# A change to a kernel

A Trainium2 kernel in raw Bass. Each change is traced through the code before it is run; then its result is given, and at the end why.

## The inputs

From the reference program:

~~~python
kernel_name = 'mk_gnn_ffn_d2_gnn_r8_4e0767'
~~~

The reference program's inputs, by name, type and shape:

~~~text
x: float32 [1250, 512]
src: int32 [20000]
dst: int32 [20000]
edge_attr_4: float32 [20000, 4]
edge_attr_8: float32 [20000, 8]
edge_weight: float32 [20000]
L0_gnn_weight: float32 [512, 512]
L0_gnn_bias: float32 [512]
L0_ffn_ln1_g: float32 [512]
L0_ffn_ln1_b: float32 [512]
L0_ffn_wq: float32 [512, 512]
L0_ffn_wk: float32 [512, 512]
L0_ffn_wv: float32 [512, 512]
L0_ffn_wo: float32 [512, 512]
L0_ffn_ln2_g: float32 [512]
L0_ffn_ln2_b: float32 [512]
L0_ffn_wr: float32 [512, 64]
L0_ffn_w1: float32 [64, 512, 256]
L0_ffn_b1: float32 [64, 256]
L0_ffn_w2: float32 [64, 256, 512]
L0_ffn_b2: float32 [64, 512]
L1_gnn_W_up0: float32 [128, 128]
L1_gnn_W_up1: float32 [128, 128]
L1_gnn_W_mlp1: float32 [8, 64]
L1_gnn_W_mlp2: float32 [64, 64]
L1_gnn_W_mlp3: float32 [64, 64]
L1_gnn_W_mlp4: float32 [64, 512]
L1_gnn_W_out0: float32 [256, 128]
L1_gnn_W_out1: float32 [256, 128]
L1_ffn_router_w1: float32 [128, 512]
L1_ffn_router_b1: float32 [128]
L1_ffn_router_w2: float32 [8, 128]
L1_ffn_router_b2: float32 [8]
L1_ffn_norm_s_w: float32 [512]
L1_ffn_norm_s_b: float32 [512]
L1_ffn_norm_t_w: float32 [512]
L1_ffn_norm_t_b: float32 [512]
L1_ffn_sp_in_w: float32 [4, 1536, 512]
L1_ffn_sp_in_b: float32 [4, 1536]
L1_ffn_sp_out_w: float32 [4, 512, 512]
L1_ffn_sp_out_b: float32 [4, 512]
L1_ffn_tq_w: float32 [4, 512, 512]
L1_ffn_tq_b: float32 [4, 512]
L1_ffn_tk_w: float32 [4, 512, 512]
L1_ffn_tk_b: float32 [4, 512]
L1_ffn_tv_w: float32 [4, 512, 512]
L1_ffn_tv_b: float32 [4, 512]
L1_ffn_tp_w: float32 [4, 512, 512]
L1_ffn_tp_b: float32 [4, 512]
L1_ffn_cross_in_w: float32 [1536, 512]
L1_ffn_cross_in_b: float32 [1536]
L1_ffn_cross_out_w: float32 [512, 512]
L1_ffn_cross_out_b: float32 [512]
L1_ffn_norm_mlp_w: float32 [512]
L1_ffn_norm_mlp_b: float32 [512]
L1_ffn_mlp_w1: float32 [2048, 512]
L1_ffn_mlp_b1: float32 [2048]
L1_ffn_mlp_w2: float32 [512, 2048]
L1_ffn_mlp_b2: float32 [512]
~~~

## The kernel

This version passes the check below. Parts that the changes do not touch are left out, as marked.

~~~python
from contextlib import ExitStack, contextmanager
import numpy as np
import concourse.bass as bass
from concourse import mybir
F32 = mybir.dt.float32
BF16 = mybir.dt.bfloat16
I32 = mybir.dt.int32
U32 = mybir.dt.uint32
ALU = mybir.AluOpType
ACT = mybir.ActivationFunctionType
AX = mybir.AxisListType.X
N = 1250
D = 512
TN = 125
NT = N // TN
# ... lines 16 to 27 left out
HEADS = 8
HD = D // HEADS
EXPERTS = 64
# ... lines 31 to 36 left out
COLS = [slice(0, 512), slice(512, 1024), slice(1024, N)]
PCOL = {}
_at = 0
for _n, _w in (("ln1_g", 4), ("ln1_b", 4), ("ln2_g", 4), ("ln2_b", 4), ("ns_w", 4), ("ns_b", 4),
               ("nt_w", 4), ("nt_b", 4), ("nm_w", 4), ("nm_b", 4), ("co_b", 4), ("mlp_b1", 16),
               ("rt_b1", 1), ("moe_b1", EXPERTS * FF // 128)):
    PCOL[_n] = slice(_at, _at + _w)
# ... lines 44 to 67 left out
def make_constants(nc, c):
    with stage(nc, "made", "loaded") as (block, made, loaded):
# ... lines 70 to 74 left out
        def _(pool):
# ... lines 76 to 78 left out
            pool.memset(c.ones[:, :], 1.0).then_inc(made, 1)
# ... lines 80 to 94 left out
def normalize(nc, c, src, first_out=None, last_out=None, double=False, targets=(), column=None,
              send=None, columns=()):
    column = column or (lambda k: slice(128 * k, 128 * k + 128))
    with ExitStack() as ctx:
        sb = lambda name, shape, dt=F32: ctx.enter_context(nc.sbuf_tensor(f"{name}_{nc.next_id()}", shape, dt))
# ... lines 100 to 105 left out
        ps = ctx.enter_context(nc.psum_tensor(f"ln_ps_{nc.next_id()}", [128, 4, 512], F32))
        passes = [(x, y), (y, z)] if double else [(x, y)]
        with stage(nc, "loaded", "loaded2", "own", "var", "rooted", "normed", "turned", "copied", "stored", "copied2",
                   "sent") as (
                block, loaded, loaded2, own_s, var, rooted, normed, turned, copied, stored, copied2, sent):
            if send is not None:
                @block.gpsimd
                def _(pool):
                    send_edges(pool, send, columns, sent)
            halves = [slice(0, NT // 2), slice(NT // 2, NT)]
# ... lines 116 to 131 left out
            def _(dve):
                own = Chain(dve, own_s)
                for k, (a, b) in enumerate(passes):
# ... lines 135 to 142 left out
                    own.mark(dve.tensor_scalar(root[:, :], mv[:, :, 1], EPS, None, ALU.add))
# ... lines 144 to 147 left out
                    for i in range(NT):
                        dve.tensor_scalar(b[:, i, :], a[:, i, :], mv[:, i, 0:1], root[:, i:i + 1],
                                          ALU.subtract, ALU.mult).then_inc(normed, 1)
                    dve.wait_ge(normed, NT * (k + 1))
                if len(targets) > 1:
                    d, g, b = targets[1]
                    for i in range(NT):
                        dve.wait_ge(copied, i + 1)
                        for k in range(DC):
                            ins = dve.tensor_scalar(d[:, k, TN * i:TN * i + TN], ps[:, i % 4, TN * k:TN * k + TN],
                                                    g[:, k:k + 1], b[:, k:k + 1], ALU.mult, ALU.add)
                        ins.then_inc(copied2, 1)
            @block.scalar
            def _(act):
# ... lines 162 to 164 left out
                if targets:
                    d, g, b = targets[0]
                    for i in range(NT):
                        act.wait_ge(turned, i + 1)
                        if g is None:
                            ins = act.activation(d[:, :, TN * i:TN * i + TN],
                                                 ps[:, i % 4, 0:DC * TN].rearrange("p (k n) -> p k n", k=DC), ACT.Copy)
# ... lines 172 to 177 left out
            def _(pe):
                if targets:
                    for i in range(NT):
# ... lines 181 to 187 left out
                        ins.then_inc(turned, 1)
def project_tokens(nc, c, src_t, nk, w_d, out_d, bias_d=None, residuals=(), width=D, send=None, columns=()):
    with ExitStack() as ctx:
        sb = lambda name, shape, dt=F32: ctx.enter_context(nc.sbuf_tensor(f"{name}_{nc.next_id()}", shape, dt))
# ... lines 192 to 195 left out
        ps = ctx.enter_context(nc.psum_tensor(f"pt_ps_{nc.next_id()}", [128, 4, 512], F32))
        with stage(nc, "weights", "res0", "res1", "summed", "added", "st0", "st1", "own", "sent") as (
                block, weights, res0, res1, summed, added, st0, st1, own_s, sent):
            if send is not None:
                @block.gpsimd
                def _(pool):
                    send_edges(pool, send, columns, sent)
# ... lines 203 to 233 left out
            def _(dve):
                own = Chain(dve, own_s)
                dve.wait_ge(weights, 16 * (nk // 4 + (bias is not None)))
                for i in range(NT):
# ... lines 238 to 247 left out
                    for n, t in enumerate(terms):
                        ins = dve.tensor_tensor(out, cur, t, ALU.add)
# ... lines 250 to 253 left out
def project_features(nc, c, src_t, w_d, bias_d, nout, dst_t, residual_t=None, func=None, pick=None):
    with ExitStack() as ctx:
        sb = lambda name, shape, dt=F32: ctx.enter_context(nc.sbuf_tensor(f"{name}_{nc.next_id()}", shape, dt))
        w = sb("pf_w", [128, DC, 128 * nout])
        bias = sb("pf_bias", [128, nout])
        ps = ctx.enter_context(nc.psum_tensor(f"pf_ps_{nc.next_id()}", [128, 6, 512], F32))
        units = [(o, s) for o in range(nout) for s in COLS]
        with stage(nc, "weights", "summed", "done") as (block, weights, summed, done):
# ... lines 262 to 268 left out
            def _(pe):
                pe.wait_ge(weights, 32)
                for u, (o, s) in enumerate(units):
# ... lines 272 to 277 left out
            if func is None:
                @block.vector
                def _(dve):
                    dve.wait_ge(weights, 32)
                    for u, (o, s) in enumerate(units):
                        dve.wait_ge(summed, u + 1)
                        cur = ps[:, u % 6, 0:s.stop - s.start]
                        if residual_t is None:
                            ins = dve.tensor_scalar(dst_t[:, o, s], cur, bias[:, o:o + 1], None, ALU.add)
                        else:
                            ins = dve.scalar_tensor_tensor(dst_t[:, o, s], cur, bias[:, o:o + 1],
                                                           residual_t[:, o, s], ALU.add, ALU.add)
                        ins.then_inc(done, 1)
            else:
                @block.scalar
                def _(act):
                    act.wait_ge(weights, 32)
                    for u, (o, s) in enumerate(units):
# ... lines 296 to 298 left out
def attention(nc, c, q_src, kv_src, out_t, wq_d, wk_d, wv_d, bq_d, bk_d, bv_d, causal=False, pick=None, send=None):
    biased = bq_d is not None
    F32R = mybir.dt.float32r
    with ExitStack() as ctx:
        sb = lambda name, shape, dt=F32: ctx.enter_context(nc.sbuf_tensor(f"{name}_{nc.next_id()}", shape, dt))
        wq, wk, wv = (sb(f"at_w{n}", [128, DC, 128]) for n in "qkv")
        bias_all = sb("at_ball", [128, 3, HEADS // 2])
        bias = sb("at_bias", [128, 3])
        bq, bk, bv = (bias[:, n:n + 1] for n in range(3))
        q_two = [sb(f"at_q{h}", [128, N], F32R) for h in range(2)]
        k_hi = [sb(f"at_kh{h}", [128, N], F32R) for h in range(2)]
        k_lo = [sb(f"at_kl{h}", [128, N], F32R) for h in range(2)]
        v_two = sb("at_v", [TN, NT, 2, 2, HD], F32R)
# ... lines 312 to 318 stand in the diff
        neg_max = sb("at_max", [TN, 2 * NT])
        total = sb("at_sum", [TN, 2 * NT])
        inverse = sb("at_inv", [TN, 2 * NT])
        if send is not None:
            table_d, rows, slots = send
            SEND = EC // (HEADS // 2)
            rows_now = sb("at_rows", [TN, SEND, ROW])
            slots_now = sb("at_slots", [TN, SEND], I32)
        pscore = ctx.enter_context(nc.psum_tensor(f"at_ps_{nc.next_id()}", [128, 5, 512], F32))
        pturn = ctx.enter_context(nc.psum_tensor(f"at_pt_{nc.next_id()}", [128, 2, 512], F32))
        pout = ctx.enter_context(nc.psum_tensor(f"at_po_{nc.next_id()}", [128, 512], F32))
        TAIL = N - 1024
        flat = pscore[:, :, :].rearrange("p a b -> p (a b)")
        score = [flat[:, 0:N], flat[:, 5 * 512 - N:5 * 512]]
        pieces = [[(0, 512), (512, 1024), (1024, N)], [(TAIL, TAIL + 512), (TAIL + 512, N), (0, TAIL)]]
        units = [(h, i) for h in range(2) for i in range(NT)]
        NU = len(units)
        keys = [(i // 2 * 2 + 2 if causal else NT) for _, i in units]
        parts = [-(-n // 4) for n in keys]
        upto = lambda u: sum(parts[:u])
        q_bank = [pscore[:, n, :] for n in range(3)]
        k_bank = [pscore[:, 3, :], pscore[:, 4, :], pscore[:, 2, :]]
        v_bank = [pturn[:, 0, :], pturn[:, 1, :], pout]
        def load_pair(sp, e, pair, sem):
            for dst, src in ((wq, wq_d), (wk, wk_d), (wv, wv_d)):
                sp.dma_start(dst[:, :, :], src(e, pair)).then_inc(sem, 16)
        def scale_q(pool, loaded, scaled):
            pool.wait_ge(loaded, 48)
            pool.tensor_scalar(wq[:, :, :], wq[:, :, :], HD ** -0.5, None, ALU.mult).then_inc(scaled, 1)
            pool.wait_ge(scaled, 1)
        with stage(nc, "filled", "loaded", "bias_in", "scaled") as (block, filled, loaded, bias_in, scaled):
            @block.vector
            def _(dve):
                dve.memset(ones[:, :], 1.0).then_inc(filled, 1)
                if not biased:
                    dve.memset(bias_all[:, :, :], 0.0).then_inc(filled, 1)
                dve.wait_ge(filled, 1 + (not biased))
            @block.sync
            def _(sp):
                e = sp.value_load(pick, min_val=0, max_val=3) if pick is not None else None
                load_pair(sp, e, 0, loaded)
                if biased:
                    for n, b in enumerate((bq_d, bk_d, bv_d)):
                        sp.dma_start(bias_all[:, n, :], b(e)).then_inc(bias_in, 16)
            @block.gpsimd
            def _(pool):
                scale_q(pool, loaded, scaled)
                if biased:
                    pool.wait_ge(bias_in, 48)
                    pool.tensor_scalar(bias_all[:, 0, :], bias_all[:, 0, :], HD ** -0.5, None, ALU.mult).then_inc(scaled, 1)
                    pool.wait_ge(scaled, 2)
# ... lines 370 to 378 stand in the diff
                    e = sp.value_load(pick, min_val=0, max_val=3) if pick is not None else None
                    sp.wait_ge(v_sum, NT)
                    sp.wait_ge(q_hi, 6)
                    sp.wait_ge(q_lo, 6)
                    sp.wait_ge(k_high, 12)
                    sp.wait_ge(k_low, 12)
                    load_pair(sp, e, (pair + 1) % (HEADS // 2), loaded)
                @block.gpsimd
                def _(pool):
                    pool.tensor_copy(bias[:, :], bias_all[:, :, bass.ds(pair, 1)].rearrange("p n a -> p (n a)"))\
                        .then_inc(bias_set, 1)
                    if send is not None:
# ... lines 391 to 402 stand in the diff
                            for t in range(SEND * u // NU, SEND * (u + 1) // NU):
# ... lines 404 to 415 stand in the diff
                def _(pe):
                    def project(w, src, dst, s, ready):
                        for k in range(DC):
                            ins = pe.matmul(dst[:, 0:s.stop - s.start], w[:, k, :], src[:, k, s],
                                            start=(k == 0), stop=(k == DC - 1))
                        ins.then_inc(ready, 1)
                    for n, s in enumerate(COLS):
                        project(wq, q_src, q_bank[n], s, q_sum)
# ... lines 424 to 436 left out
                    def score_part(u, n):
                        if not u < NU:
                            return
                        h, i = units[u]
                        w = TN * keys[u]
                        there = [(a, min(b, w)) for a, b in pieces[u % 2] if a < w]
                        if n >= len(there):
                            return
                        a, b = there[n]
                        if u >= 2 and n == 0:
                            pe.wait_ge(exp_done, u - 1)
                        if u >= 1 and a == (0 if u % 2 else 1024):
                            pe.wait_ge(exp_done, u)
                        for m, k in enumerate((k_hi[h], k_lo[h])):
                            ins = pe.matmul(score[u % 2][0:TN, a:b], q_two[h][:, TN * i:TN * i + TN], k[:, a:b],
                                            start=(m == 0), stop=(m == 1))
                        if n == len(there) - 1:
                            ins.then_inc(scored, 1)
                    def turn_part(u, n):
                        if not 0 <= u < NU or n >= parts[u]:
                            return
                        if u == 0 and n == 0:
                            pe.wait_ge(v_high, 3)
                            pe.wait_ge(v_low, 3)
                        if n == 0:
                            pe.wait_ge(exp_done, u + 1)
                        g = upto(u) + n
                        if g >= 2:
                            pe.wait_ge(lo_done, g - 1)
                        for j in range(4 * n, min(4 * n + 4, keys[u])):
                            ins = pe.transpose(pturn[0:TN, g % 2, TN * (j % 4):TN * (j % 4) + TN],
                                               p[:, u % 2, TN * j:TN * j + TN], c.ident[0:TN, 0:TN])
                        ins.then_inc(turned, 1)
                    def duo_sum(q, half):
                        if not 0 <= q < NU // 2:
                            return
                        h, u = units[2 * q][0], 2 * q + 1
# ... lines 474 to 483 stand in the diff
                            ins = pe.matmul(pout[:, 0:2 * TN], v_two[:, j, h, :, :].rearrange("p a d -> p (a d)"),
                                            src[:, q % 2, j, :], start=(half == 0 and j == 0),
                                            stop=(half == 1 and j == keys[u] - 1))
# ... lines 487 to 497 stand in the diff
                    for n, s in enumerate(COLS):
                        act.wait_ge(q_sum, n + 1)
                        for h in range(2):
                            r = slice(64 * h, 64 * h + 64)
                            act.activation(q_two[h][r, s], q_bank[n][r, 0:s.stop - s.start], ACT.Identity,
                                           bias=bq[r, 0:1]).then_inc(q_hi, 1)
                    for n, s in enumerate(COLS):
                        act.wait_ge(k_sum, n + 1)
                        for h in range(2):
                            r = slice(64 * h, 64 * h + 64)
                            for to in (r, slice(64 - 64 * h, 128 - 64 * h)):
                                act.activation(k_hi[h][to, s], k_bank[n][r, 0:s.stop - s.start], ACT.Identity,
                                               bias=bk[r, 0:1]).then_inc(k_high, 1)
                    for n in range(3):
                        m = min(4, NT - 4 * n)
                        act.wait_ge(v_sum, 4 * n + m)
                        act.activation(v_two[:, 4 * n:4 * n + m, :, 0, :],
                                       v_bank[n][0:TN, 0:128 * m].rearrange("p (a h d) -> p a h d", a=m, h=2),
                                       ACT.Copy).then_inc(v_high, 1)
                    def high_part(u, n):
                        if not 0 <= u < NU or n >= parts[u]:
                            return
                        if u % 2 == 0 and n == 0 and u >= 4:
                            act.wait_ge(pv_done, u // 2 - 1)
                        g = upto(u) + n
                        act.wait_ge(turned, g + 1)
                        m = min(4, keys[u] - 4 * n)
                        act.activation(p_hi[:, u // 2 % 2, 4 * n:4 * n + m, TN * (u % 2):TN * (u % 2) + TN],
                                       pturn[0:TN, g % 2, 0:TN * m].rearrange("p (a b) -> p a b", b=TN),
# ... lines 527 to 532 stand in the diff
                            if t >= 2:
                                act.wait_ge(turned, upto(t - 1))
# ... lines 535 to 550 stand in the diff
                        for h in range(2):
                            r, other = slice(64 * h, 64 * h + 64), slice(64 - 64 * h, 128 - 64 * h)
                            dve.wait_ge(q_hi, 2 * n + 2)
                            dve.scalar_tensor_tensor(q_two[h][other, s], q_bank[n][r, 0:s.stop - s.start], bq[r, 0:1],
                                                     q_two[h][r, s].bitcast(F32), ALU.add, ALU.subtract).then_inc(q_lo, 1)
                    for n, s in enumerate(COLS):
                        for h in range(2):
                            r, other = slice(64 * h, 64 * h + 64), slice(64 - 64 * h, 128 - 64 * h)
                            dve.wait_ge(k_high, 4 * n + 4)
                            for to in (r, other):
                                dve.scalar_tensor_tensor(k_lo[h][to, s], k_bank[n][r, 0:s.stop - s.start],
                                                         bk[r, 0:1], k_hi[h][r, s].bitcast(F32), ALU.add, ALU.subtract)\
# ... lines 563 to 569 left out
                    for s in range(NU + 4):
                        if 1 <= s <= NU:
# ... lines 572 to 574 left out
                            if causal:
                                m = TN * (2 - u % 2)
                                late = score[u % 2][0:TN, w - m:w]
                                dve.tensor_tensor(late, late, c.causal[:, 0:m], ALU.add).then_inc(masked, 1)
                                dve.wait_ge(masked, u + 1)
                            dve.tensor_reduce(neg_max[:, u:u + 1], score[u % 2][0:TN, 0:w], AX, ALU.max, negate=True)\
                                .then_inc(max_ready, 1)
                        u = s - 2
                        for n in range(parts[u] if 0 <= u < NU else 0):
                            g = upto(u) + n
                            dve.wait_ge(hi_done, g + 1)
                            if u % 2 == 0 and n == 0 and u >= 4:
                                dve.wait_ge(pv_done, u // 2 - 1)
                            m = min(4, keys[u] - 4 * n)
# ... lines 589 to 610 stand in the diff
        pool.indirect_dma_start(table_d, bass.IndirectOffsetOnAxis(ap=slots[:, t:t + 1], axis=0),
                                rows[:, t, :], None).then_inc(sent, 16)
    pool.wait_ge(sent, 16 * len(columns))
def place_edges(nc, c, key_d, other_d, w_d, a4_d, a8_d, table_d, tile_base, rows, slot_i, send=None, columns=()):
    with ExitStack() as ctx:
        sb = lambda name, shape, dt=F32: ctx.enter_context(nc.sbuf_tensor(f"{name}_{nc.next_id()}", shape, dt))
        key = sb("so_key", [TN, EC], I32)
        rows_i = rows[:, :, :].bitcast(I32)
# ... lines 619 to 639 left out
        ps = ctx.enter_context(nc.psum_tensor(f"so_ps_{nc.next_id()}", [128, 8, 512], F32))
# ... lines 641 to 643 left out
        with stage(nc, "loaded", "own", "zeroed", "hot", "counted", "placed", "filled", "sent") as (
                block, loaded, own_s, zeroed, hot, counted, placed, filled, sent):
# ... lines 646 to 656 left out
            def _(pe):
                pe.wait_ge(hot, NT)
                for n, j, m in banks:
                    pe.matmul(ps[:, n, 0:m * EC], c.ones[0:TN, :], oh[:, j:j + m, :].rearrange("p a b -> p (a b)"),
# ... lines 661 to 665 left out
            def _(dve):
# ... lines 667 to 676 left out
                for j in range(2, NT):
                    own.step(dve.scalar_tensor_tensor(bucket[:, :], keyf[:, :], float(TN * j), bucket[:, :],
                                                      ALU.is_ge, ALU.add))
                own.mark(dve.scalar_tensor_tensor(rows[:, :, 1], bucket[:, :], -float(TN), keyf[:, :],
                                                  ALU.mult, ALU.add))
# ... lines 682 to 687 left out
                own.step(dve.tensor_tensor_scan(run[:, :], flat[:, :], flat[:, :], 0.0, ALU.add, ALU.bypass))
# ... lines 689 to 694 left out
                own.step(dve.tensor_scalar(count_i[:, :], count[:, :], float(TE - 1), None, ALU.add))
# ... lines 696 to 698 left out
                own.step(dve.tensor_tensor_scan(off[:, :], ntile[:, :], ntile[:, :], 0.0, ALU.add, ALU.bypass))
                own.step(dve.tensor_tensor(off[:, :], off[:, :], ntile[:, :], ALU.subtract))
                own.step(dve.scalar_tensor_tensor(delta[:, :], off[:, :], float(TE), start[:, 0:NT],
                                                  ALU.mult, ALU.subtract))
                own.step(dve.tensor_scalar(base[:, :], c.iota[:, 0:NS], off[:, 1:2], None, ALU.is_ge))
                for j in range(2, NT):
                    own.step(dve.scalar_tensor_tensor(base[:, :], c.iota[:, 0:NS], off[:, j:j + 1], base[:, :],
                                                      ALU.is_ge, ALU.add))
                own.mark(dve.tensor_copy(tile_base[:, :], base[0:1, :]))
                dve.wait_ge(counted, 8)
                for n, j, m in banks:
                    own.mark(dve.tensor_tensor(val[:, j:j + m, :].rearrange("p a b -> p (a b)"),
                                               run[0:TN, j * EC:(j + m) * EC], ps[0:TN, 4 + n, 0:m * EC], ALU.add))
                own.join()
                for j in range(NT):
                    own.mark(dve.scalar_tensor_tensor(val[:, j, :], val[:, j, :], delta[0:TN, j:j + 1], oh[:, j, :],
                                                      ALU.add, ALU.mult))
                own.join()
                own.step(dve.tensor_reduce(slot[:, :], val[:, :, :].rearrange("p j t -> p t j"), AX, ALU.add))
# ... lines 718 to 721 left out
                dve.scalar_tensor_tensor(slot_i[:, :], part_i[:, :], float(NS), tile_i[:, :],
                                         ALU.mult, ALU.add).then_inc(placed, 1)
                dve.wait_ge(placed, 1)
            if send is not None:
                @block.gpsimd
                def _(pool):
                    send_edges(pool, send, columns, sent)
def graph_sum0(nc, c, table_d, tile_base, support_d, x_d, bias_d, out_d):
    with ExitStack() as ctx:
        sb = lambda name, shape, dt=F32: ctx.enter_context(nc.sbuf_tensor(f"{name}_{nc.next_id()}", shape, dt))
# ... lines 732 to 736 left out
        ps = ctx.enter_context(nc.psum_tensor(f"g0_ps_{nc.next_id()}", [128, 4, 512], F32))
        with stage(nc, "loaded", "own") as (block, loaded, own_s):
# ... lines 739 to 743 left out
            def _(dve):
                dve.wait_ge(loaded, 32)
                for i in range(NT):
                    dve.tensor_tensor(acc[:, i, :], acc[:, i, :], bias[:, :], ALU.add).then_inc(own_s, 1)
                dve.wait_ge(own_s, NT)
        table = table_d.rearrange("(p t) c -> p t c", p=128)
        with nc.Fori(0, TURNS) as g:
            with stage(nc, "loaded", "hot_ready", "summed", "added", *(f"got{i}" for i in range(RING))) as (
                    block, loaded, hot_ready, summed, added, *got_s):
                @block.sync
                def _(sp):
                    sp.dma_start(edges[:, :, :], table[:, bass.ds(g * GL, GL), :]).then_inc(loaded, 16)
                    sp.wait_ge(loaded, 16)
                @block.gpsimd
                def _(pool):
                    pool.wait_ge(loaded, 16)
                    ids = edges[:, :, :].bitcast(I32)
                    for i in range(GL):
                        if i >= RING:
                            pool.wait_ge(summed, i - RING + 1)
                        pool.indirect_dma_start(got[:, i % RING, :], None, support_d,
                                                bass.IndirectOffsetOnAxis(ap=ids[:, i, 0:1], axis=0))\
                            .then_inc(got_s[i % RING], 16)
                @block.vector
                def _(dve):
                    dve.wait_ge(loaded, 16)
                    for i in range(GL + 4):
                        if i < GL:
                            dve.tensor_scalar(hot[:, i, :], c.iota[:, 0:TN], edges[:, i, 1:2], edges[:, i, 2:3],
                                              ALU.is_equal, ALU.mult).then_inc(hot_ready, 1)
                        if i >= 4:
                            t = i - 4
                            at = dve.value_load(tile_base[0:1, bass.ds(g * GL + t, 1)], min_val=0, max_val=NT - 1)
# ... lines 777 to 779 left out
                            dst = acc[:, bass.ds(at, 1), :].rearrange("p a b -> p (a b)")
                            dve.tensor_tensor(dst, dst, ps[0:TN, t % 4, :], ALU.add).then_inc(added, 1)
# ... lines 782 to 796 left out
def route_tokens(nc, c, xn_t, wr_d, b2_d, slot_tok, y_row, gate, moe_bias_d):
    with ExitStack() as ctx:
        sb = lambda name, shape, dt=F32: ctx.enter_context(nc.sbuf_tensor(f"{name}_{nc.next_id()}", shape, dt))
# ... lines 800 to 808 left out
        both = sb("rt_both", [TN, NT, EXPERTS], BF16)
        before = sb("rt_before", [TN, NT, EXPERTS])
# ... lines 811 to 818 left out
        ps = ctx.enter_context(nc.psum_tensor(f"rt_ps_{nc.next_id()}", [128, 8, 512], F32))
        with stage(nc, "loaded", "own", "logits", "shifted", "exps", "hot_ready", "ranked", "named_ready", "tokens",
                   "spread_ready", "turned", "copied", "biased", "kept", "stored") as (
                block, loaded, own_s, logits, shifted, exps, hot_ready, ranked, named_ready, tokens, spread_ready,
                turned, copied, biased, kept, stored):
# ... lines 824 to 831 left out
            def _(pe):
# ... lines 833 to 839 left out
                for i in range(NT):
                    dst = ps[0:TN, 2 + i // 8, EXPERTS * (i % 8):EXPERTS * (i % 8) + EXPERTS]
                    for j in range(i):
                        pe.matmul(dst, c.ones[0:TN, 0:TN], both[:, j, :], start=(j == 0), stop=False)
                    pe.matmul(dst, c.lower[0:TN, 0:TN], both[:, i, :], start=(i == 0), stop=True).then_inc(ranked, 1)
# ... lines 845 to 850 left out
                for i in range(NT):
                    pe.transpose(ps[0:EXPERTS, 5, 0:TN], spread[:, i, :],
                                 c.ident[0:TN, 0:TN]).then_inc(turned, 1)
# ... lines 854 to 856 left out
                    pe.matmul(ps[0:TN, 6 + i % 2, :], spread_t[:, i, :], b2[:, :], start=True, stop=True).then_inc(biased, 1)
            @block.scalar
            def _(act):
                act.wait_ge(shifted, 1)
                act.activation(probs[:, :, :], logit[:, :, :], ACT.Exp).then_inc(exps, 1)
                for i in range(NT):
                    act.wait_ge(turned, i + 1)
                    act.activation(spread_t[:, i, :], ps[0:EXPERTS, 5, 0:TN], ACT.Copy)\
                        .then_inc(copied, 1)
                    act.wait_ge(biased, i + 1)
                    act.activation(yb[:, i, :], ps[0:TN, 6 + i % 2, :], ACT.Copy).then_inc(kept, 1)
            @block.vector
            def _(dve):
                own = Chain(dve, own_s)
                peak, total, inv, pair = (small[:, n, :] for n in range(4))
# ... lines 872 to 881 left out
                own.step(dve.tensor_reduce(total, probs[:, :, :], AX, ALU.add))
                own.step(dve.reciprocal(inv, total))
                own.step(dve.tensor_tensor(probs[:, :, :], probs[:, :, :], bc(inv, EXPERTS), ALU.mult))
# ... lines 885 to 889 left out
                own.step(dve.tensor_tensor(pair, top[:, :, 0], top[:, :, 1], ALU.add))
                own.step(dve.reciprocal(pair, pair))
                for k in range(2):
                    own.mark(dve.tensor_copy(expert[:, k, :], idx[:, :, k]))
                    own.mark(dve.tensor_tensor(gate[:, k, :], top[:, :, k], pair, ALU.mult))
# ... lines 895 to 900 left out
                dve.tensor_tensor(both[:, :, :], hot[:, 0, :, :], hot[:, 1, :, :], ALU.add).then_inc(hot_ready, 1)
# ... lines 902 to 907 left out
                for k in range(2):
                    own.step(dve.tensor_tensor(mine[:, :, :], before[:, :, :], hot[:, k, :, :], ALU.mult))
                    own.step(dve.tensor_reduce(pos[:, k, :], mine[:, :, :], AX, ALU.add))
                for k in range(2):
                    for i in range(NT):
                        own.mark(dve.tensor_scalar(place[:, k, i, :], c.iota[0:TN, 0:CAP], pos[:, k, i:i + 1], None,
                                                   ALU.is_equal))
                        own.mark(dve.tensor_scalar(named[:, k, i, :], c.iota[0:TN, 0:EXPERTS], expert[:, k, i:i + 1],
                                                   c.node[0:TN, i:i + 1], ALU.is_equal, ALU.mult))
# ... lines 917 to 919 left out
                own.mark(dve.tensor_tensor(gate[:, :, :], gate[:, :, :], keep[:, :, :], ALU.mult))
                own.step(dve.tensor_scalar(pos[:, :, :], pos[:, :, :], float(CAP - 1), None, ALU.min))
                own.step(dve.scalar_tensor_tensor(y_row[:, :, :], expert[:, :, :], float(CAP), pos[:, :, :],
                                                  ALU.mult, ALU.add))
                for i in range(NT):
                    own.mark(dve.tensor_scalar(spread[:, i, :], c.iota[0:TN, 0:EXPERTS], expert[:, 0, i:i + 1],
                                               gate[:, 0, i:i + 1], ALU.is_equal, ALU.mult))
                    own.mark(dve.tensor_scalar(mine[:, i, :], c.iota[0:TN, 0:EXPERTS], expert[:, 1, i:i + 1],
                                               gate[:, 1, i:i + 1], ALU.is_equal, ALU.mult))
                own.join()
                dve.tensor_tensor(spread[:, :, :], spread[:, :, :], mine[:, :, :], ALU.add).then_inc(spread_ready, 1)
                dve.wait_ge(tokens, 1)
                own.step(dve.tensor_copy(slot_tok[:, :], ps[0:CAP, 4, 0:EXPERTS]))
def run_experts(nc, c, z_d, slot_tok, w1_d, w2_d, y_d):
    TURN, SLOTS, XS = 16, 8, 4
    MC = FF // 128
    with ExitStack() as ctx:
        sb = lambda name, shape, dt=F32: ctx.enter_context(nc.sbuf_tensor(f"{name}_{nc.next_id()}", shape, dt))
# ... lines 938 to 948 left out
        py = ctx.enter_context(nc.psum_tensor(f"mo_py_{nc.next_id()}", [128, 2, 512], F32))
        w1_v = w1_d.rearrange("e (k p) f -> p e k f", p=128)
        w2_v = w2_d.rearrange("e (k p) f -> p e k f", p=128)
        def load_expert(sp, slot, e, sem):
            for dst, src in ((w1, w1_v), (w2, w2_v)):
                sp.dma_start(dst[:, slot, :, :], src[:, bass.ds(e, 1), :, :].rearrange("p e k f -> p (e k) f")).then_inc(sem, 16)
# ... lines 955 to 965 left out
        def turn(g, last):
            with stage(nc, "now_ready", "turned", "xt_ready", "h_sum", "h_ready", "y_sum", "y_ready", "y0", "y1",
                       *(f"x{i}" for i in range(XS)), *(f"w{i}" for i in range(SLOTS))) as (
                    block, now_ready, turned, xt_ready, h_sum, h_ready, y_sum, y_ready, y0, y1, *more):
# ... lines 970 to 979 left out
                def _(pool):
                    pool.wait_ge(now_ready, 1)
                    for e in range(TURN + XS):
                        if e < TURN:
                            if e >= XS:
                                pool.wait_ge(turned, e - XS + 1)
                            pool.indirect_dma_start(x[:, e % XS, :], None, z_d,
                                                    bass.IndirectOffsetOnAxis(ap=ids_now[:, e:e + 1], axis=0))\
                                .then_inc(x_in[e % XS], 16)
                        if e >= XS:
                            f = e - XS
                            pool.wait_ge(y_ready, f + 1)
                            pool.dma_start(y_d[bass.ds(g * TURN + f, 1), :, :].rearrange("e s d -> (e s) d"),
# ... lines 993 to 996 left out
                def _(pe):
                    for e in range(TURN + 2):
                        if e < TURN:
# ... lines 1000 to 1005 left out
                            ins.then_inc(turned, 1)
# ... lines 1007 to 1029 left out
                def _(act):
                    act.wait_ge(now_ready, 2)
                    for e in range(TURN + 1):
                        if e < TURN:
                            act.wait_ge(turned, e + 1)
# ... lines 1035 to 1051 left out
                def _(dve):
                    dve.tensor_copy(ids_now[:, :], ids[:, bass.ds(g * TURN, TURN)]).then_inc(now_ready, 1)
                    dve.tensor_copy(b1_now[:, :], c.pcol[:, PCOL["moe_b1"]][:, bass.ds(g * (TURN * MC), TURN * MC)])\
# ... lines 1055 to 1063 left out
def combine_experts(nc, c, y_d, y_row, gate, parts, out_d):
    with ExitStack() as ctx:
        sb = lambda name, shape, dt=F32: ctx.enter_context(nc.sbuf_tensor(f"{name}_{nc.next_id()}", shape, dt))
# ... lines 1067 to 1071 left out
        with stage(nc, "ready", "loaded", "loaded1", "got0", "got1", "own", "stored") as (
# ... lines 1073 to 1083 left out
            def _(pool):
                pool.wait_ge(ready, 1)
                for i in range(NT):
                    for k in range(2):
                        pool.indirect_dma_start(got[:, k, i, :], None, rows,
                                                bass.IndirectOffsetOnAxis(ap=ids[:, k, i:i + 1], axis=0))\
                            .then_inc((got0, got1)[k], 16)
            @block.vector
            def _(dve):
# ... lines 1093 to 1099 left out
                for i in range(NT):
                    for n in range(2):
                        own.step(dve.tensor_tensor(acc[:, i, :], acc[:, i, :], part[:, n, i, :], ALU.add))
                    for k in range(2):
                        own.step(dve.scalar_tensor_tensor(acc[:, i, :], got[:, k, i, :], gate[:, k, i:i + 1],
                                                          acc[:, i, :], ALU.mult, ALU.add))
def edge_mlp(nc, c, table_d, w_d, h_d):
# ... lines 1107 to 1109 left out
    with ExitStack() as ctx:
        sb = lambda name, shape, dt=F32: ctx.enter_context(nc.sbuf_tensor(f"{name}_{nc.next_id()}", shape, dt))
# ... lines 1112 to 1117 left out
        ps = ctx.enter_context(nc.psum_tensor(f"em_ps_{nc.next_id()}", [128, 8, 512], F32))
# ... lines 1119 to 1137 left out
        with stage(nc, "turned", "copied", "s1", "s2", "s3", "a1", "a2", "a3", "st0", "st1") as (
                block, turned, copied, s1, s2, s3, a1, a2, a3, st0, st1):
            s, a, st = (s1, s2, s3), (a1, a2, a3), (st0, st1)
            @block.tensor
            def _(pe):
                for g in range(GROUPS + 3):
                    if g < GROUPS:
                        if g >= 2:
                            pe.wait_ge(copied, g - 1)
                        pe.transpose(ps[0:GE * 8, 6 + g % 2, 0:TE], attr[:, g * GE:(g + 1) * GE, :]
                                     .rearrange("p t c -> p (t c)"), c.ident[:, :]).then_inc(turned, 1)
                    for layer in range(3):
# ... lines 1150 to 1158 left out
                        for half in range(2):
                            dst = ps[:, 2 * layer + half, :]
                            if layer == 0:
                                for i in range(HG):
                                    lo, hi = max(i * TE, half * HW), min((i + 1) * TE, (half + 1) * HW)
                                    if lo < hi:
                                        ins = pe.matmul(dst[:, lo - half * HW:hi - half * HW], w1[:, i, :],
                                                        a_t[:, t % 2, lo - i * TE:hi - i * TE], start=True, stop=True)
                            else:
                                ins = pe.matmul(dst[:, 0:HW], w23[:, layer - 1, :],
# ... lines 1169 to 1171 left out
            def _(dve):
                for g in range(GROUPS):
                    dve.wait_ge(turned, g + 1)
# ... lines 1175 to 1201 left out
def up_project(nc, c, x_t, up_d, out_d):
    with ExitStack() as ctx:
        sb = lambda name, shape, dt=F32: ctx.enter_context(nc.sbuf_tensor(f"{name}_{nc.next_id()}", shape, dt))
        up = sb("up_w", [128, 2, 128])
        y = sb("up_y", [TN, NT, D])
        ps = ctx.enter_context(nc.psum_tensor(f"up_ps_{nc.next_id()}", [128, 4, 512], F32))
        with stage(nc, "loaded", "summed", "copied", "stored") as (block, loaded, summed, copied, stored):
# ... lines 1209 to 1226 left out
            def _(act):
                for i in range(NT):
                    act.wait_ge(summed, i + 1)
                    act.activation(y[:, i, :], ps[0:TN, i % 4, :], ACT.Copy, scale=128 ** -0.5).then_inc(copied, 1)
def graph_sum1(nc, c, table_d, tile_base, nodes_d, h_d, w4_d, out0_d, out1_d, x_d, out_d):
    HG = GE // 2
    with ExitStack() as ctx:
        sb = lambda name, shape, dt=F32: ctx.enter_context(nc.sbuf_tensor(f"{name}_{nc.next_id()}", shape, dt))
# ... lines 1235 to 1237 left out
        with ExitStack() as inner:
# ... lines 1239 to 1265 left out
            with nc.Fori(0, TURNS) as g:
                with stage(nc, "loaded", "h_in", "hot_ready", "weighed", "w_copied", "bp_ready", "dp_ready", "msg_v",
# ... lines 1268 to 1273 left out
                    def _(sp):
                        sp.dma_start(edges[:, :, :], table[:, bass.ds(g * GL, GL), :]).then_inc(loaded, 16)
                        sp.dma_start(h[:, :, :], h_d[bass.ds(g * (GL // GE), GL // GE), :, :]
# ... lines 1277 to 1280 left out
                    def _(pool):
                        pool.wait_ge(loaded, 16)
                        ids = edges[:, :, :].bitcast(I32)
                        for i in range(GL + RING - 2):
                            if i < GL:
# ... lines 1286 to 1288 left out
                                pool.indirect_dma_start(got[:, i % RING, :], None, nodes_d,
                                                        bass.IndirectOffsetOnAxis(ap=ids[:, i, 0:1], axis=0))\
                                    .then_inc(got_s[i % RING], 16)
                            if i >= RING - 2:
# ... lines 1293 to 1295 left out
                                pool.tensor_scalar(hot[:, t % 3, 0, :], c.iota[:, 0:TN], edges[:, t, 1:2],
                                                   edges[:, t, 4:5], ALU.is_equal, ALU.mult).then_inc(hot_ready, 1)
# ... lines 1298 to 1301 left out
                                pool.tensor_tensor(
# ... lines 1303 to 1305 left out
                                    ALU.mult).then_inc(msg_p, 1)
# ... lines 1307 to 1330 left out
                    def _(act):
                        act.wait_ge(loaded, 16)
                        for i in range(GL + 1):
                            if i < GL:
# ... lines 1335 to 1338 left out
                                act.activation(w[:, i % 2, :], pw[:, i % 2, :], ACT.Copy).then_inc(w_copied, 1)
                                got_wait(act, i)
                                act.activation(dot[:, i % 2, :], got[:, i % RING, 128:256], ACT.Copy,
                                               scale=edges[:, i, 5:6]).then_inc(dp_ready, 1)
                            if i >= 1:
# ... lines 1344 to 1347 left out
                                for m in range(3):
                                    ins = act.activation(msg[:, t % 3, 640 + 128 * m:768 + 128 * m], both[:, t % 3, :],
                                                         ACT.Copy, scale=edges[:, t, 5 + m:6 + m])
                                ins.then_inc(msg_a, 1)
                    @block.vector
                    def _(dve):
                        own = Chain(dve, own_s)
                        dve.wait_ge(loaded, 16)
                        def add(t, n):
# ... lines 1357 to 1360 left out
                            dst = acc[:, bass.ds(at[0], 1), 512 * n:512 * n + 512].rearrange("p a b -> p (a b)")
# ... lines 1362 to 1365 left out
                        for i in range(GL + 3):
# ... lines 1367 to 1369 left out
                            if i < GL:
# ... lines 1371 to 1376 left out
                                dve.tensor_tensor(both[:, i % 3, :], w[:, i % 2, 128:256], s0, ALU.mult).then_inc(bp_ready, 1)
# ... lines 1378 to 1389 left out
                            if i < GL:
                                own.join()
                                dve.tensor_tensor(msg[:, i % 3, 512:640], w[:, i % 2, 384:512], dot[:, i % 2, :],
                                                  ALU.mult).then_inc(msg_v, 1)
# ... lines 1394 to 1399 left out
        with stage(nc, "loaded", "turned", "copied", "summed", "added", "stored") as (
# ... lines 1401 to 1409 left out
            def _(pe):
                for i in range(NT):
# ... lines 1412 to 1416 left out
                    ins.then_inc(turned, 1)
# ... lines 1418 to 1426 left out
            def _(act):
                for i in range(NT):
                    act.wait_ge(turned, i + 1)
# ... lines 1430 to 1436 left out
            def _(dve):
                dve.wait_ge(loaded, 16)
                for i in range(NT):
# ... lines 1440 to 1442 left out
                    dve.tensor_tensor(xm, xm, po[0:TN, i % 2, 128:512].rearrange("p (m v) -> p m v", m=3),
                                      ALU.add).then_inc(added, 1)
def pick_experts(nc, c, x_d, w1_d, w2_d, b2_d, picked):
    with ExitStack() as ctx:
        sb = lambda name, shape, dt=F32: ctx.enter_context(nc.sbuf_tensor(f"{name}_{nc.next_id()}", shape, dt))
# ... lines 1448 to 1457 left out
        ps = ctx.enter_context(nc.psum_tensor(f"ro_ps_{nc.next_id()}", [128, 3, 512], F32))
# ... lines 1459 to 1516 left out
        sb = lambda name, shape, dt=F32: ctx.enter_context(nc.sbuf_tensor(name, shape, dt))
# ... lines 1518 to 1521 left out
        c.ones = sb("ones", [128, 128], BF16)
# ... lines 1523 to 1642 left out
~~~

## The check

Each version is built for the chip and then run in the instruction-level simulator with its race detector on. The run must end, and the outputs must be finite and agree with the reference within bounds. A version can fail by a data race, a semaphore race, a deadlock, NaN or inf, wrong values, a read of memory that it has not written, or a refusal by the build. The simulator fills memory that was never written with NaN and refuses most reads of bytes that still belong to an earlier tile.

## Change 1, to the kernel above

~~~diff
--- before.py
+++ after.py
@@ -312,7 +312,7 @@
         p = sb("at_p", [TN, 2, N])
         p_hi = sb("at_phi", [TN, 2, NT, 2 * TN], F32R)
         p_lo = sb("at_plo", [TN, 2, NT, 2 * TN], F32R)
-        part_sum = sb("at_part", [128, 2 * TN])
+        sums = sb("at_sums", [128, 2, 3, 2 * TN])
         whole = sb("at_whole", [128, 2 * TN])
         diag = sb("at_diag", [TN, 4, TN])
         ones = sb("at_ones", [TN, 128])
@@ -370,9 +370,9 @@
         with nc.Fori(0, HEADS // 2) as pair:
             with stage(nc, "loaded", "scaled", "q_sum", "k_sum", "v_sum", "q_hi", "q_lo", "k_high", "k_low", "v_high",
                        "v_low", "scored", "masked", "max_ready", "exp_done", "inv_done", "diag_made", "turned", "hi_done", "lo_done",
-                       "pv_done", "half_out", "whole_out", "o_done", "bias_set", "o_biased", "staged", "sent") as (
+                       "pv_done", "out_read", "whole_made", "o_done", "bias_set", "o_biased", "staged", "sent") as (
                     block, loaded, scaled, q_sum, k_sum, v_sum, q_hi, q_lo, k_high, k_low, v_high, v_low, scored,
-                    masked, max_ready, exp_done, inv_done, diag_made, turned, hi_done, lo_done, pv_done, half_out, whole_out,
+                    masked, max_ready, exp_done, inv_done, diag_made, turned, hi_done, lo_done, pv_done, out_read, whole_made,
                     o_done, bias_set, o_biased, staged, sent):
                 @block.sync
                 def _(sp):
@@ -391,12 +391,26 @@
                         pool.tensor_copy(rows_now[:, :, :], rows[:, bass.ds(pair * SEND, SEND), :]).then_inc(staged, 1)
                         pool.tensor_copy(slots_now[:, :], slots[:, bass.ds(pair * SEND, SEND)]).then_inc(staged, 1)
                         pool.wait_ge(staged, 2)
+                    def finish(q):
+                        h, i = units[2 * q]
+                        r = slice(HD * h, HD * h + HD)
+                        pool.wait_ge(out_read, 3 * q + 3)
+                        pool.tensor_tensor(whole[r, :], sums[r, q % 2, 0, :], sums[r, q % 2, 1, :],
+                                           ALU.add).then_inc(whole_made, 1)
+                        pool.wait_ge(whole_made, q + 1)
+                        dst = out_t[r, bass.ds(pair, 1), TN * i:TN * i + 2 * TN]
+                        pool.tensor_tensor(dst.rearrange("p a n -> p (a n)"), whole[r, :], sums[r, q % 2, 2, :],
+                                           ALU.mult).then_inc(o_done, 1)
+                        pool.wait_ge(o_done, q + 1)
                     for u in range(NU):
+                        if u >= 6 and u % 2 == 0:
+                            finish(u // 2 - 3)
                         pool.wait_ge(inv_done, u + 1)
                         if u >= 4:
                             pool.wait_ge(pv_done, (u - 4) // 2 + 1)
                         pool.tensor_scalar(diag[:, u % 4, :], c.ident[0:TN, 0:TN], inverse[:, u:u + 1], None, ALU.mult)\
                             .then_inc(diag_made, 1)
+                        pool.wait_ge(diag_made, u + 1)
                         if u == NU // 2:
                             scale_q(pool, loaded, scaled)
                         if send is not None:
@@ -404,12 +418,13 @@
                                 pool.indirect_dma_start(
                                     table_d, bass.IndirectOffsetOnAxis(ap=slots_now[:, t:t + 1], axis=0),
                                     rows_now[:, t, :], None).then_inc(sent, 16)
+                    for q in range(NU // 2 - 3, NU // 2):
+                        finish(q)
                     if biased:
                         for h in range(2):
-                            pool.wait_ge(o_done, NU // 4 * (h + 1))
                             dst = out_t[HD * h:HD * h + HD, bass.ds(pair, 1), :].rearrange("p a n -> p (a n)")
                             pool.tensor_scalar(dst, dst, bv[HD * h:HD * h + HD, :], None, ALU.add).then_inc(o_biased, 1)
-                        pool.wait_ge(o_biased, 2)
+                            pool.wait_ge(o_biased, h + 1)
                     if send is not None:
                         pool.wait_ge(sent, 16 * SEND)
                 @block.tensor
@@ -474,10 +489,10 @@
                         if half == 0:
                             pe.wait_ge(lo_done, upto(u + 1))
                             if q >= 1:
-                                pe.wait_ge(o_done, q)
+                                pe.wait_ge(out_read, 3 * q)
                             pe.wait_ge(diag_made, 2 * q + 2)
                             for m in range(2):
-                                pe.matmul(pout[:, 256 + TN * m:256 + TN * m + TN], ones[:, :],
+                                pe.matmul(pout[:, TN * (2 + m):TN * (3 + m)], ones[:, :],
                                           diag[:, (2 * q + m) % 4, :], start=True, stop=True)
                         src = (p_hi, p_lo)[half]
                         for j in range(keys[u]):
@@ -487,11 +502,13 @@
                         if half == 1:
                             ins.then_inc(pv_done, 1)
                     for s in range(NU + 4):
-                        for n in range(3):
-                            turn_part(s - 2, n)
-                            score_part(s, n)
-                            if n == 1:
-                                duo_sum((s - 4) // 2, s % 2)
+                        turn_part(s - 2, 0)
+                        turn_part(s - 2, 1)
+                        score_part(s, 0)
+                        score_part(s, 1)
+                        duo_sum((s - 4) // 2, s % 2)
+                        turn_part(s - 2, 2)
+                        score_part(s, 2)
                 @block.scalar
                 def _(act):
                     act.wait_ge(bias_set, 1)
@@ -527,6 +544,7 @@
                                        ACT.Copy).then_inc(hi_done, 1)
                     for s in range(NU + 4):
                         high_part(s - 2, 0)
+                        high_part(s - 2, 1)
                         if 1 <= s <= NU:
                             t = s - 1
                             act.wait_ge(max_ready, t + 1)
@@ -535,16 +553,16 @@
                             w = TN * keys[t]
                             act.activation(p[:, t % 2, 0:w], score[t % 2][0:TN, 0:w], ACT.Exp,
                                            bias=neg_max[:, t:t + 1], accum_out=total[:, t:t + 1]).then_inc(exp_done, 1)
-                        for n in (1, 2):
-                            high_part(s - 2, n)
+                        high_part(s - 2, 2)
                         if s >= 5 and s % 2 == 1:
                             q = (s - 5) // 2
-                            h = units[2 * q][0]
                             act.wait_ge(pv_done, q + 1)
-                            if q >= 1:
-                                act.wait_ge(whole_out, q)
-                            act.activation(part_sum[HD * h:HD * h + HD, :], pout[HD:2 * HD, 0:2 * TN], ACT.Copy)\
-                                .then_inc(half_out, 1)
+                            if q >= 2:
+                                act.wait_ge(o_done, q - 1)
+                            r = slice(HD * units[2 * q][0], HD * units[2 * q][0] + HD)
+                            act.activation(sums[r, q % 2, 0, :], pout[0:HD, 0:2 * TN], ACT.Copy).then_inc(out_read, 1)
+                            act.activation(sums[r, q % 2, 1, :], pout[HD:2 * HD, 0:2 * TN], ACT.Copy).then_inc(out_read, 1)
+                            act.activation(sums[r, q % 2, 2, :], pout[r, 2 * TN:4 * TN], ACT.Copy).then_inc(out_read, 1)
                 @block.vector
                 def _(dve):
                     for n, s in enumerate(COLS):
@@ -589,22 +607,10 @@
                             at = (slice(None), u // 2 % 2, slice(4 * n, 4 * n + m), slice(TN * (u % 2), TN * (u % 2) + TN))
                             dve.tensor_tensor(p_lo[at], pturn[0:TN, g % 2, 0:TN * m].rearrange("p (a b) -> p a b", b=TN),
                                               p_hi[at].bitcast(F32), ALU.subtract).then_inc(lo_done, 1)
-                        if s >= 5 and s % 2 == 1:
-                            q = (s - 5) // 2
-                            h, i = units[2 * q]
-                            dve.wait_ge(half_out, q + 1)
-                            r = slice(HD * h, HD * h + HD)
-                            if q >= 1:
-                                dve.wait_ge(o_done, q)
-                            dve.tensor_tensor(whole[r, :], pout[0:HD, 0:2 * TN], part_sum[r, :], ALU.add).then_inc(whole_out, 1)
-                            dve.wait_ge(whole_out, q + 1)
-                            dst = out_t[r, bass.ds(pair, 1), TN * i:TN * i + 2 * TN]
-                            dve.tensor_tensor(dst.rearrange("p a n -> p (a n)"), whole[r, :], pout[r, 256:256 + 2 * TN],
-                                              ALU.mult).then_inc(o_done, 1)
                         if 1 <= s <= NU:
                             dve.wait_ge(exp_done, s)
                             dve.reciprocal(inverse[:, s - 1:s], total[:, s - 1:s]).then_inc(inv_done, 1)
-                    dve.wait_ge(o_done, NU // 2)
+                    dve.wait_ge(inv_done, NU)
 def send_edges(pool, send, columns, sent):
     table_d, rows, slots = send
     for t in columns:
~~~

### Trace

1. The hunks in order.
 - `part_sum` [128, 250] becomes `sums` [128, 2, 3, 250].
 - Semaphores `half_out` and `whole_out` become `out_read` and `whole_made`.
 - Pool gains `finish(q)`, called at even u ≥ 6 and three times after the loop, plus a wait on its own `diag_made`.
 - The biased tail drops its `o_done` wait and waits `o_biased` per h.
 - `duo_sum` waits `out_read` 3q, and its totals move from column 256 to 250 of `pout`.
 - PE order becomes turn 0, turn 1, score 0, score 1, duo, turn 2, score 2.
 - ACT runs `high_part(s-2, 1)` before the Exp and makes three copies out of `pout`.
 - DVE loses the combining block and ends on `inv_done`.

2. Space: `sums` takes 2·3·250·4 = 6000 bytes per partition against 1000, a growth of 5000. The callers' tensors that are live with it stand in omitted lines, so no total can be formed.

3. Is `pout` still one legal bank? The totals take columns 250..374 and 375..499, the value sums 0..249; the end is 500 ≤ 512. Every start clears the written bits of the bank on the quadrants it writes, as the Trainium skill's PSUM page says, but not the data. Both totals are issued with `start=True` before the accumulating group's own start at `half == 0 and j == 0`, and no other start reaches `pout` until the next q. The totals keep their data and the group keeps its bits through half 1.

4. Operands of the new instructions. ACT reads PSUM `pout[0:HD]`, `pout[HD:2*HD]`, `pout[r, 2*TN:4*TN]` and writes fp32 SBUF at `r`, which starts at partition 0 or 64. Pool's `tensor_tensor` reads only `sums` and `whole`, both SBUF, on the same partitions as its output, so the rule that GpSimd cannot access PSUM holds. The ones matmul fills all 128 rows, so `pout[r, ...]` was written for either h. Column order in the third slot is m = 0, then m = 1, which matches `TN*i` to `TN*i + 2*TN`. `sums[r, q%2, 0..2]` are all written under `out_read` 3q+1..3q+3 before `finish(q)` reads them.

5. PE against ACT on `pout`. Can duo q+1 overwrite before the copies of q end? Half 0 waits `out_read` 3(q+1), which counts all three copies of every earlier q. ACT waits `pv_done` q+1 before it copies. For q = 0 there is no wait, but `pout` as `v_bank[2]` was consumed earlier: `turn_part(0, 0)` waits `v_high` 3 and `v_low` 3. DVE no longer touches `pout` in this phase, which removes one party from the bank.

6. Reuse of `sums`. ACT at q writes slot q%2, last used by q-2. It waits `o_done` q-1 for q ≥ 2, which means finish(0..q-2) have completed their second operation. For q = 2: `o_done` 1. For q = 9: `o_done` 8, that is finish(7). Within `finish`, `whole` is read only after `whole_made` q+1 and rewritten only after `o_done` of the previous call, waited by Pool itself. Those waits also order the Q7 cores. No overlap remains.

7. Does Pool's new position make a cycle? finish(q) stands at u = 2q+6. At u = 6, finish(0) needs `out_read` 3, from ACT at s = 5, which needs `pv_done` 1, from PE at s = 5. That needs `diag_made` 2, already made at u = 1. A middle one: ACT q = 4 at s = 13 waits `o_done` 3, finish(2) at Pool u = 10. Pool arrives there after u = 9, needing `inv_done` 10 (DVE s = 10) and `pv_done` 3 (PE s = 9); both precede s = 13. PE duo 4 at s = 12 needs `diag_made` 10, Pool u = 9, past finish(1) at u = 8, whose copies come from ACT s = 7. `scale_q` at u = 10 comes after finish(2) and waits only a load released early in the pair.

8. The end. u = 18 runs finish(6), needing `out_read` 21 from s = 17. u = 19 needs `inv_done` 20 (s = 20) and `pv_done` 8 (PE s = 19). Then finish(7) needs 24 from ACT s = 19; ACT q = 8 at s = 21 needs `o_done` 7, finish(6). ACT q = 9 at s = 23 needs `o_done` 8, finish(7). finish(9) needs `out_read` 30. Everything is met in order.

9. ACT now runs `high_part(s-2, 1)` before Exp t = s-1. Could PE hold back that turn while waiting for the Exp? PE issues turn 0 and turn 1 first in iteration s; they wait `exp_done` s-1 (ACT iteration s-1) and `lo_done` g-1. For n = 1, g-1 = upto(s-2), all of unit s-3, finished by DVE in iteration s-1. So both turns precede any PE wait on `exp_done` s. Score 2 of an even unit waits `exp_done` s, as does the a = 0 piece of an odd unit.

10. Causal shape: unit 1 has w = 250, so its pieces are (226, 250) and (0, 226), and the `exp_done` wait falls at n = 1. For u = 3, w = 500, likewise. At that point turn 1, if it exists, is already issued, so ACT's `high_part(s-2, 1)` is satisfied and the Exp follows. Exp needs `max_ready` s, which DVE gives at the head of iteration s from `scored` s, complete in PE iteration s-1. turn 2 waits `lo_done` of part 0 of the same unit, fed by ACT's high 0 and DVE iteration s. The reorder closes without a cycle.

11. Waits lost with the DVE block. DVE's `p_lo` writes still have `pv_done` u//2-1, and `hi_done` orders `pturn` reads. `diag` slot u%4 keeps its `pv_done` wait. The bias pass runs after all ten finishes on Pool, each waited through `o_done`, so dropping `NU // 4 * (h + 1)` loses nothing. Final counts are waited: `out_read` 30, `whole_made` 10, `o_done` 10, `diag_made` 20, `inv_done` 20, `o_biased` 2.

12. Could a wait be met by wrong increments? `out_read` comes from ACT alone, which the Trainium skill calls strict FIFO, and the next three increments lie behind duo q+1, which waits for this set. `o_done` comes from Pool alone, with a wait after each.

13. Weighing: the riskiest new access is ACT's overwrite of `sums[r, q % 2]` beside Pool's reads, closed by `act.wait_ge(o_done, q - 1)`. The 5000 bytes of growth remain the one unformed quantity. The forecast is that the version passes.

Verdict before the run: it passes the check (chance of passing: 88 in 100).

### Result

The version failed with a data race.

~~~text
RaceCondition: Serialization hazard (Pool instruction with Q7 core 4 reading SBUF partitions 64-79 then Pool instruction with Q7 core 0 reading SBUF partitions 64-79): the earlier instruction completes at semaphore $127 >= 512 and engine Pool has only waited for $127 >= 0 when the current instruction issues; two Q7 cores both reading, or both writing, the same 16 SBUF partitions at the same time can corrupt data and hang the Pool engine (seen on trn2 hardware). Make the Pool engine wait for the earlier instruction's completion before it issues the current one.
Earlier instruction:
I-3485 :  PL DMACopy out=[dt.float32@table1_set:[[16, 21504], [1, 16]]] in=[dt.float32@at_rows_3134_set+496:[[640, 125], [1, 16]], dt.int32@at_slots_3135_set+31:[[40, 125], [1, 1]], R[Pool_last_index_3483]] queue=qPoolDynamic mode=Copy oob_is_err=True cce_op=AluOpType.bypass single_packet=False ant_dge_precooked=False  update:S[sent_3230]+=16
Current instruction:
I-3487 :  PL TensorTensor wait:S[out_read_3224]>=18 out=[dt.float32@at_whole_3128_set+16000:[[250, 64], [1, 250]]] in=[dt.float32@at_sums_3127_set+96750:[[1500, 64], [1, 250]], dt.float32@at_sums_3127_set+97000:[[1500, 64], [1, 250]]] op=AluOpType.add  update:S[whole_made_3225]++1
~~~

## Trying a fix

The message names an indirect DMA whose operands start at partition 0, so core 4 reads partitions 64-79, then the first `tensor_tensor` of `finish`, whose operands start at partition 64, so core 0 reads them. Its wait, `out_read` 18 = 3·5+3, means q = 5, the first with h = 1, called at u = 16. The slot strides 40 and 640 = 40·16 give SEND = 40: two sends per unit, 32 through u = 15, and 32·16 = 512 on `sent`. Pool waits `sent` only at the end. The change set this off by moving the combining from DVE to `finish`; step 6 counted only `finish`'s own waits. Each h = 1 call (q = 5 to 9) must wait for every send issued so far. Waiting inside `finish` covers all five and also the biased tail.

~~~diff
--- before.py
+++ after.py
@@ -396,4 +396,6 @@
                         r = slice(HD * h, HD * h + HD)
                         pool.wait_ge(out_read, 3 * q + 3)
+                        if send is not None and h == 1:
+                            pool.wait_ge(sent, 16 * (SEND * min(2 * q + 6, NU) // NU))
                         pool.tensor_tensor(whole[r, :], sums[r, q % 2, 0, :], sums[r, q % 2, 1, :],
                                            ALU.add).then_inc(whole_made, 1)
~~~

The waits become 512 at q = 5, 576 at q = 6 and 640 for q = 7 to 9: exactly the sends issued by then, so none waits for a send still behind it. Later sends are issued after the wait, so their increments cannot fill the count. The sends need nothing from the other engines, so no cycle is added. The bias copy and early copies are ordered through `bias_set` and `staged`. A later hidden fault remains the main risk. Chance of passing: 88 in 100.

The patched version passed the check.

The run shows that the waits for 512, 576 and 640 end and are enough; no chip ran the patched version. It cures the fault: each send issued so far has completed before an add starts at partition 64. "Each h = 1 call (q = 5 to 9) must wait" goes too far: at q = 8 and 9 Pool has already waited for 640. Given up is the overlap of issued sends with the h = 1 finishes; those with h = 0 may still overlap them. With `send`, the final `sent` wait now repeats one already met.

## Why change 1 failed

The rule comes from the message: two Q7 cores may not both read, or both write, the same 16 partitions while the earlier instruction is incomplete. In a Pool compute instruction the cores are counted from the operand's start partition, so where starts differ and both instructions read, or both write, the same 16 partitions, a wait or an explicit drain must imply the earlier instruction's completion, directly or through another engine. Before the change the combining ran on DVE, which kept those starts out of Pool's loop. The hazard is real on trn2: a chip could suffer corruption or a hang.

The trace in hindsight. Step 6 went wrong: "Those waits also order the Q7 cores." `whole_made` and `o_done` order the `finish` operations, and the new `diag_made` wait covers the diagonals. Neither covers the neighbour on Pool, `pool.indirect_dma_start`. Step 4 noticed the start at "partition 0 or 64" but tested memory legality, equal partitions, column order and prior writes, not the core map. Step 13 therefore named the wrong access as the riskiest and forecast a pass.

The print showed it: `r = slice(HD * h, HD * h + HD)`, the send loop inside `for u in range(NU)`, and the lone late `sent` wait. Step 11 also passed the bias tail, whose h = 1 operation starts at 64, without asking about `sent`. That tail lacked such a wait before the change too; whether any call has both `biased` and `send` is not printed. In the patched version the waits inside `finish` cover it.

To carry over. When work moves onto Pool, list every Pool instruction still incomplete there, indirect DMAs included, and check that, where its start partition differs and it and the new work both read, or both write, the same 16 partitions, a wait or an explicit drain implies its completion.
